# A change to a kernel

A Trainium2 kernel in raw Bass. Each change is traced through the code before it is run; then its result is given, and at the end why.

## The inputs

From the reference program:

~~~python
kernel_name = 'mk_decoder_preln_d2_seqx_r8_edf5b8'
~~~

The reference program's inputs, by name, type and shape:

~~~text
x: float32 [64, 64, 128]
ctx_1024: float32 [64, 64, 128]
L0_attn_wq: float32 [128, 128]
L0_attn_bq: float32 [128]
L0_attn_wk: float32 [128, 128]
L0_attn_bk: float32 [128]
L0_attn_wv: float32 [128, 128]
L0_attn_bv: float32 [128]
L0_attn_wo: float32 [128, 128]
L0_attn_bo: float32 [128]
L0_xattn_igate_kernel: float32 [384, 4]
L0_xattn_igate_bias: float32 [4]
L0_xattn_fgate_kernel: float32 [384, 4]
L0_xattn_fgate_bias: float32 [4]
L0_xattn_outnorm_scale: float32 [128]
L0_ffn_sW1: float32 [1, 128, 512]
L0_ffn_sb1: float32 [1, 512]
L0_ffn_sW2: float32 [1, 512, 128]
L0_ffn_sb2: float32 [1, 128]
L0_ffn_rW1: float32 [15, 128, 256]
L0_ffn_rb1: float32 [15, 256]
L0_ffn_rW2: float32 [15, 256, 128]
L0_ffn_rb2: float32 [15, 128]
L0_ffn_gW: float32 [128, 15]
L0_ffn_gb: float32 [15]
L1_attn_Wq: float32 [128, 128]
L1_attn_Wk: float32 [128, 128]
L1_attn_Wv: float32 [128, 128]
L1_attn_Wo: float32 [128, 128]
L1_xattn_gamma_x: float32 [128]
L1_xattn_beta_x: float32 [128]
L1_xattn_gamma_l: float32 [128]
L1_xattn_beta_l: float32 [128]
L1_xattn_Wq: float32 [128, 512]
L1_xattn_Wkv: float32 [128, 1024]
L1_xattn_Wo: float32 [512, 128]
L1_ffn_phi: float32 [128, 64, 32]
L1_ffn_W: float32 [64, 128, 128]
L1_ffn_b: float32 [64, 128]
~~~

## The kernel

This version passes the check below. Parts that the changes do not touch are left out, as marked.

~~~python
from contextlib import ExitStack
import numpy as np
import concourse.bass as bass
from concourse import mybir
from concourse.alu_op_type import AluOpType as ALU
ACT = mybir.ActivationFunctionType
F32 = mybir.dt.float32
BF16 = mybir.dt.bfloat16
F32R = mybir.dt.float32r
AX = mybir.AxisListType.X
P = 128
B, S, D = 64, 64, 128
NT = B * S // P
PER = P // S
# ... lines 15 to 60 left out
def load_and_norm(nc, g, io):
# ... lines 62 to 64 left out
    with Mem(nc, "ld") as m:
        ctx = m.sb("ctx", [P, R, D])
# ... lines 67 to 69 left out
        xn = m.sb("xn", [P, R, D])
        cn = m.sb("cn", [P, R, D])
# ... lines 72 to 157 left out
class Norm:
    def __init__(self, m, g, levels, x_made, keep=False):
# ... lines 160 to 164 left out
        self.xn = m.sb("n_xn", [P, 2, levels, D])
# ... lines 166 to 222 left out
def attention(nc, g, io, layer):
# ... lines 224 to 226 left out
    with Mem(nc, f"at{layer}") as m:
# ... lines 228 to 232 left out
        if rope:
            table = m.sb("table", [P, 4, S])
            cols = m.sb("cols", [P, 5])
            bo = m.sb("bo", [P, D])
            loads += [(table[:, :, :], io["c_rope8"].rearrange("p (a s) -> p a s", a=4)), (cols[:, :], io["w0_cols"]),
                      (bo[:, :], io["w0_bo"].rearrange("(a d) -> a d", a=1).to_broadcast([P, D]))]
# ... lines 239 to 248 left out
        p_qk, p_v, p_o, p_y = m.ps("p_qk"), m.ps("p_v"), m.ps("p_o"), m.ps("p_y")
        p_s = [m.ps(f"p_s{i}") for i in range(2)]
# ... lines 251 to 254 left out
        s_done, maxed, exped, centred, c_exped = (m.sem(n) for n in ("s_done", "maxed", "exped", "centred", "c_exped"))
        summed, inverted, probs_ready = m.sem("summed"), m.sem("inverted"), m.sem("probs_ready")
# ... lines 257 to 269 left out
        def _(pe):
# ... lines 271 to 273 left out
            def turn(t, u):
# ... lines 275 to 285 left out
                if has(k):
# ... lines 287 to 291 left out
                    pe.matmul(p_y[:, 0:D], oT[:, u % 2, :], w["wo"][:, :], start=True, stop=True).then_inc(y_done, 1)
# ... lines 293 to 327 left out
                if has(k):
                    if has(t - 2):
                        pe.wait_ge(x_made, t - 1)
                    norm.pe_transpose(pe, k, v, p_y[:, P:2 * P])
                k, v = t + 2, (u + 2) % R
                if has(k):
                    pe.wait_ge(q_ready, k + 1)
                    pe.wait_ge(kblk_ready, k + 1)
                    for hf in range(2):
                        if has(k - 1):
                            pe.wait_ge(centred if hf else exped, k)
                        pe.matmul(p_s[hf][:, :], pick[:, :], bias[:, hf * half:(hf + 1) * half], start=True, stop=False)
                        for b in range(PER):
                            mm = pe.matmul(p_s[hf][S * b:S * b + S, :], qT[:, v, b * S:(b + 1) * S],
# ... lines 342 to 345 left out
        def _(dve):
            dve.memset(vblk[:, :, :, :, :], 0.0).then_inc(zeroed, 1)
            dve.wait_ge(consts_in, 16 * len(loads))
            def turn(t, u):
                k, v = t + 1, (u + 1) % R
                if has(k):
                    scores = [p_s[hf][:, :].rearrange("p (h k) -> p h k", h=HH) for hf in range(2)]
# ... lines 353 to 359 left out
                    dve.tensor_tensor(pr[:, v, half:].rearrange("p (h k) -> p h k", h=HH), scores[1],
                                      col_bc(small[:, v, 0, HH:NH], S), ALU.add).then_inc(centred, 1)
                k = t - 2
                if has(k):
# ... lines 364 to 368 left out
                    dve.tensor_tensor(x, p_y[:, 0:D], x, ALU.add).then_inc(x_made, 1)
# ... lines 370 to 373 left out
                if has(k):
                    dve.wait_ge(c_exped, k + 1)
                    dve.tensor_reduce(small[:, v, 1, HH:NH], pr[:, v, half:].rearrange("p (h k) -> p h k", h=HH), AX, ALU.add).then_inc(summed, 1)
# ... lines 377 to 388 left out
                if has(k):
                    dve.wait_ge(summed, k + 1)
# ... lines 391 to 428 left out
        def _(act):
            act.wait_ge(consts_in, 16 * len(loads))
            act.wait_ge(zeroed, 1)
            def turn(t, u):
# ... lines 433 to 441 left out
                if has(k):
# ... lines 443 to 445 left out
                    for h in range(HH):
                        op = act.activation(pr[:, v, h * S:(h + 1) * S], p_s[0][:, h * S:(h + 1) * S], ACT.Exp,
                                            bias=small[:, v, 0, h:h + 1], accum_out=small[:, v, 1, h:h + 1])
                    op.then_inc(exped, 1)
                    act.wait_ge(centred, k + 1)
# ... lines 451 to 482 left out
                if has(t - 2 - levels):
                    norm.act_copy(act, t - 2 - levels, p_y[:, P:2 * P])
            turns(act, turn, first, last, R, head=2, tail=2)
MH, MD = 4, 32
def mlstm(nc, g, io, keep=True):
    R = 4
    W = MH * S
    with Mem(nc, "ml") as m:
        wg = m.sb("wg", [P, 3, 2 * MH])
        bg = m.sb("bg", [P, 2 * MH])
        same, tri = m.sb("same", [P, P]), m.sb("tri", [P, P])
        diag, causal = m.sb("diag", [P, S]), m.sb("causal", [P, S])
        scale = m.sb("scale", [P, D])
        gate_loads = [(wg[:, a, :], io["w_mgates"][a * D:(a + 1) * D, :]) for a in range(3)]
        loads = [(bg[:, :], io["w_mbias"].rearrange("(a d) -> a d", a=1).to_broadcast([P, 2 * MH])),
                 (same[:, :], io["c_same"]), (tri[:, :], io["c_tri"]), (diag[:, :], io["c_diag"]), (causal[:, :], io["c_causal"]),
                 (scale[:, :], io["w_mscale"].rearrange("(a d) -> a d", a=1).to_broadcast([P, D]))]
# ... lines 500 to 710 left out
        def _(act):
# ... lines 712 to 717 left out
            def turn(t, u):
# ... lines 719 to 747 left out
                if has(k):
# ... lines 749 to 752 left out
                    act.activation(hs[:, v].rearrange("p h d -> p (h d)"), p_h[v][:, 0:D], ACT.Copy).then_inc(h_copied, 1)
# ... lines 754 to 762 left out
def experts(nc, g, io):
# ... lines 764 to 768 left out
    with Mem(nc, "ff") as m:
        b1, b2 = m.sb("b1", [P, NC_FF]), m.sb("b2", [NE + 1, D])
# ... lines 771 to 774 left out
        w1h, w2h = m.sb("w1h", [P, NC_FF, P], F32R), m.sb("w2h", [P, NC_FF, D], F32R)
        w1l, w2l = m.sb("w1l", [P, NC_FF, P], F32R), m.sb("w2l", [P, NC_FF, D], F32R)
# ... lines 777 to 808 left out
        p_y, p_t, p_n, p_q = m.ps("p_y"), m.ps("p_t"), m.ps("p_n"), m.ps("p_q")
        consts_in, zeroed = m.sem("consts_in"), m.sem("zeroed")
        w1_done, gelud, scaled, h_used, b_done = (m.sem(n) for n in ("w1_done", "gelud", "scaled", "h_used", "b_done"))
        y_done, y_copied, yt_done, x_made = (m.sem(n) for n in ("y_done", "y_copied", "yt_done", "x_made"))
# ... lines 813 to 849 left out
        def _(pe):
            pe.wait_ge(consts_in, 16 * len(loads))
            pe.wait_ge(zeroed, 3)
            def turn(t, u):
                on, nxt, old = live(t), live(t + 1), live(t - 1)
                def second(t, u, c):
                    wait_split(pe, t, c)
                    q = slot(u, c)
                    pe.matmul(p_y[:, :], w2h[:, c, :], hh[:, q, :], start=c == 0, stop=False)
                    pe.matmul(p_y[:, :], w2h[:, c, :], hl[:, q, :], start=False, stop=False)
                    pe.matmul(p_y[:, :], w2l[:, c, :], hh[:, q, :], start=False, stop=False).then_inc(h_used, 1)
                for c in range(NC_FF):
                    if on:
# ... lines 863 to 882 left out
                        if c == LAG and live(t - 1):
                            pe.wait_ge(y_copied, t)
                        if c >= LAG:
                            second(t, u, c - LAG)
                    if old and c < LAG:
                        second(t - 1, (u - 1) % R, NC_FF - LAG + c)
                        if c == LAG - 1:
                            pe.matmul(p_y[:, :], b2[:, :], gT[:, (u - 1) % R, :], start=False, stop=True).then_inc(y_done, 1)
# ... lines 891 to 909 left out
                    if c == AT_YT and old:
                        pe.wait_ge(y_copied, t)
# ... lines 912 to 1007 left out
        def _(act):
# ... lines 1009 to 1016 left out
            def turn(t, u):
                on, nxt, old = live(t), live(t + 1), live(t - 1)
                for c in range(NC_FF):
# ... lines 1020 to 1027 left out
                    if c == LAG and old:
# ... lines 1029 to 1031 left out
                        act.activation(yT[:, :], p_y[:, :], ACT.Copy).then_inc(y_copied, 1)
# ... lines 1033 to 1064 left out
def cross_attention(nc, g, io):
    R = 4
    K = 2 * S
    with Mem(nc, "xa") as m:
        wq, wk, wks, wv = (m.sb(n, [P, XH * XD]) for n in ("wq", "wk", "wks", "wv"))
        wo = m.sb("wo", [P, XU, D])
# ... lines 1071 to 1084 left out
        p_s = [m.ps(f"p_s{i}") for i in range(2)]
        p_t, p_o, p_y = m.ps("p_t"), m.ps("p_o"), m.ps("p_y")
# ... lines 1087 to 1107 left out
        def _(pe):
# ... lines 1109 to 1111 left out
            def scores(k, v, b):
# ... lines 1113 to 1117 left out
                for i in range(XU):
                    mm = pe.matmul(p_s[b][:, i * K:(i + 1) * K], qblk[:, v, i, b, :, :].rearrange("p h q -> p (h q)"),
# ... lines 1120 to 1129 left out
            def turn(t, u):
# ... lines 1131 to 1178 left out
                if has(t - 1):
                    norm.pe_transpose(pe, t - 1, (u - 1) % 2, p_y[:, P:2 * P])
                if has(t):
# ... lines 1182 to 1185 left out
                    for i in range(XU):
                        mm = pe.matmul(p_y[:, 0:D], oT[:, u % 2, i, :], wo[:, i, :], start=i == 0, stop=i == XU - 1)
# ... lines 1188 to 1190 left out
        def _(dve):
# ... lines 1192 to 1196 left out
            def greatest(k, v, b):
                if has(k):
# ... lines 1199 to 1201 left out
                    dve.tensor_reduce(sm[:, v, b, 0, :], p_s[b][:, :].rearrange("p (i k) -> p i k", i=XU), AX, ALU.max,
# ... lines 1203 to 1209 left out
            def turn(t, u):
# ... lines 1211 to 1232 left out
                if has(t - 1):
# ... lines 1234 to 1236 left out
                    dve.tensor_tensor(x, p_y[:, 0:D], x, ALU.add).then_inc(x_made, 1)
# ... lines 1238 to 1260 left out
        def _(act):
# ... lines 1262 to 1265 left out
            def exps(k, v, b):
                if has(k):
# ... lines 1268 to 1270 left out
                    for i in range(XU):
                        act.activation(pr[:, v, b, i, :], p_s[b][:, i * K:(i + 1) * K], ACT.Exp, bias=sm[:, v, b, 0, i:i + 1],
                                       accum_out=sm[:, v, b, 1, i:i + 1]).then_inc(exped, 1)
            def turn(t, u):
# ... lines 1275 to 1285 left out
                        act.activation(kT[:, v, 2 * i:2 * i + 2, :, 1, :].rearrange("p i b k -> p (i b) k"),
                                       pj[1 + i][:, :].rearrange("p (n c k) -> p n c k", c=2, k=S)[:, :, 1, :], ACT.Copy).then_inc(k_lat, 1)
                    if has(t - 2):
                        act.wait_ge(pv_done, t - 1)
                    for b in range(PER):
                        act.wait_ge(v_done, PER * k + b + 1)
                        act.activation(vv[:, (u + 2) % 4, b, :], pj[1 + b][:, :], ACT.Copy).then_inc(v_ready, 1)
                k, v = t + 1, (u + 1) % 2
                for b in range(PER):
                    if has(t):
                        act.wait_ge(pt_done, PER * t + b + 1)
                        if has(t - 2):
                            act.wait_ge(pv_done, t - 1)
                        act.activation(pT[:, u % 2, b].rearrange("p i k -> p (i k)"), p_t[:, :], ACT.Copy).then_inc(pt_copied, 1)
                exps(t + 1, (u + 1) % 2, 0)
                if has(t):
                    act.wait_ge(pv_done, t + 1)
                    if has(t - 2):
                        act.wait_ge(y_done, t - 1)
                    act.activation(oT[:, u % 2].rearrange("p i q -> p (i q)"), p_o[:, :], ACT.Copy).then_inc(oT_copied, 1)
                if has(t - 1):
                    norm.act_copy(act, t - 1, p_y[:, P:2 * P])
                exps(t + 1, (u + 1) % 2, 1)
            turns(act, turn, first, last, R)
SN, SP = 64, 32
CW = 256
CN = CW // SP
CQ = CW // P
CHUNKS = SN * SP // CW
TU = 2
UNITS = NT // TU
NU = CHUNKS * UNITS
LOWEST = -3e38
PIECES = 8
def phi_chunks(io):
    return io["L1_ffn_phi"].rearrange("d n p -> d (n p)").rearrange("d (c s) -> c d s", c=CHUNKS)
def soft_experts(nc, g, io, out):
    LEAD_LOGITS, LEAD_COMB, LEAD_EXP, LEAD_TURN, LEAD_NORM = 18, 10, 9, 9, 1
    RING_L, RING_C = 36, 20
    E1 = D + 2
    phi_d = phi_chunks(io)
    x_kept = nc.dram_tensor("x_kept", (P, NT, D), F32, kind="Internal").ap()
    w_d = io["w_soft"].rearrange("c d n e -> c d (n e)")
    b_d = io["L1_ffn_b"].rearrange("(c j i) e -> c i j e", c=CHUNKS, i=P // SP)
    out_d = out.rearrange("(t b) s d -> (b s) t d", b=PER)
    xnT = g["xnT"]
    with Mem(nc, "sm") as m:
        combT = m.sb("combT", [P, RING_C, CQ, TU, P])
        logits = m.sb("logits", [P, RING_L, TU, CW])
        acc = m.sb("acc", [P, NT, D + 1])
        xn = m.sb("xn", [P, NT, D])
        phi, w, wb = g["phi"], m.sb("w", [P, 2, CN, D]), m.sb("wb", [P, 2, CQ, D])
        fold = m.sb("fold", [P, P])
        top, peak, other = m.sb("top", [P, TU, CW]), m.sb("peak", [P, 2, CW]), m.sb("other", [S, CW])
        zsum, rz = m.sb("zsum", [P, 2, TU, CW]), m.sb("rz", [P, CW])
        comb = m.sb("comb", [P, 2, TU, CW])
        sT = m.sb("sT", [P, 2, TU, PER, CW])
        yy = m.sb("yy", [P, 2, TU * PER, CQ, E1])
        rmax, nmax, decay = m.sb("rmax", [P, 2, NT]), m.sb("nmax", [P, CHUNKS + 1, NT]), m.sb("decay", [P, CHUNKS, NT])
        total = m.sb("total", [P, NT])
        p_l = [m.ps(f"p_l{i}") for i in range(2)]
        p_s = [m.ps(f"p_s{i}") for i in range(2)]
        p_y = [m.ps(f"p_y{i}") for i in range(2)]
        p_o = [m.ps(f"p_o{i}") for i in range(2)]
        fold_in, x_in, kept, stored = m.sem("fold_in"), m.sem("x_in"), m.sem("kept"), m.sem("stored")
        phi_in, w_in = m.sems("phi_in", 2), m.sems("w_in", 2)
        set_up, xt_done, xt_copied = m.sem("set_up"), m.sem("xt_done"), m.sem("xt_copied")
        l_done, row_maxed, topped, l_copied = (m.sem(n) for n in ("l_done", "row_maxed", "topped", "l_copied"))
        peak_step, nmax_made, decay_made, decayed = (m.sem(n) for n in ("peak_step", "nmax_made", "decay_made", "decayed"))
        combed, turned, turn_copied = m.sem("combed"), m.sem("turned"), m.sem("turn_copied")
        centred, exped, summed, z_done, rz_made, normed = (
            m.sem(n) for n in ("centred", "exped", "summed", "z_done", "rz_made", "normed"))
        s_done, s_copied, y_done, y_copied, o_done, acc_made = (
            m.sem(n) for n in ("s_done", "s_copied", "y_done", "y_copied", "o_done", "acc_made"))
        total_made, averaged, out_made = m.sem("total_made"), m.sem("averaged"), m.sem("out_made")
        used = range(min(USED), max(USED) + 1)
        USED.clear()
        x_back = xnT[:, :].rearrange("p (t d) -> p t d", d=D)
        def pair(i, lead):
            p = i + lead
# ... lines 1366 to 1371 stand in the diff
        steps = range(-LEAD_LOGITS, NU // 2 + 1)
        with nc.Block() as block:
            @block.sync
            def _(sync):
                sync.sem_clear(used)
        with nc.Block() as block:
            @block.sync
            def _(sync):
                def phi_load(c):
                    sync.wait_ge(l_done, UNITS * (c - 1))
                    sync.dma_start(phi[:, c % 2, :], phi_d[c]).then_inc(phi_in[c % 2], 16)
                def w_load(c):
                    if c >= 2:
                        sync.wait_ge(y_done, 2 * UNITS * (c - 1))
                        sync.wait_ge(y_copied, 2 * UNITS * (c - 1))
                    sync.dma_start(w[:, c % 2, :, :].rearrange("p n e -> p (n e)"), w_d[c]).then_inc(w_in[c % 2], 16)
                    for i in range(P // SP):
                        sync.dma_start(wb[SP * i:SP * (i + 1), c % 2, :, :],
                                       b_d[c:c + 1, i, :, :].to_broadcast([SP, CQ, D])).then_inc(w_in[c % 2], 16)
                sync.dma_start(x_kept[:, :, :], g["xs"][:, :, :]).then_inc(kept, 16)
                sync.dma_start(fold[:, :], io["c_fold"]).then_inc(fold_in, 16)
                w_load(0)
                w_load(1)
                for c in range(2, CHUNKS + 2):
                    if c < CHUNKS:
                        phi_load(c)
                    if 4 <= c:
                        w_load(c - 2)
                sync.wait_ge(l_done, NU)
                sync.wait_ge(xt_done, NT // 4)
                sync.wait_ge(kept, 16)
                sync.dma_start(x_back, x_kept[:, :, :]).then_inc(x_in, 16)
                n = UNITS // PIECES
                for i in range(PIECES):
                    tiles = slice(i * n * TU, (i + 1) * n * TU)
                    sync.wait_ge(out_made, (i + 1) * n * TU)
                    sync.dma_start(out_d[:, tiles, :], acc[:, tiles, 0:D]).then_inc(stored, 16)
                sync.wait_ge(stored, 16 * PIECES)
            @block.tensor
            def _(pe):
                for i in steps:
                    c = fold_of(i)
                    if c is not None:
                        if c == 0:
                            pe.wait_ge(fold_in, 16)
                        pe.wait_ge(summed, UNITS * (c + 1))
                        pe.wait_ge(l_copied, min(2 * (i + LEAD_LOGITS), NU))
                        for a in range(TU):
                            mm = pe.matmul(p_l[1][:, 0:CW], fold[:, :], zsum[:, c % 2, a, :], start=a == 0, stop=a == TU - 1)
                        mm.then_inc(z_done, 1)
                    for j in pair(i, 0):
                        bank = (p_s, p_o)[j % 2]
                        if j == 0:
# ... lines 1425 to 1431 stand in the diff
                        for a in range(TU):
                            for b in range(PER):
                                half = slice(b * S, (b + 1) * S)
                                mm = pe.matmul(bank[b][:, a * CW:(a + 1) * CW], xn[half, (j % UNITS) * TU + a, :],
                                               logits[half, j % RING_L, a, :], start=True, stop=True)
                        mm.then_inc(s_done, 1)
                    for h in range(2):
                        for j in pair(i, LEAD_LOGITS)[h:h + 1]:
                            c, u = parts(j)
                            if u == 0 and c >= 2:
                                pe.wait_ge(phi_in[c % 2], 16 * (c // 2))
                            if j > 1:
                                pe.wait_ge(l_copied, j - 1)
                            if h == 1 and fold_of(i) is not None:
                                pe.wait_ge(rz_made, fold_of(i) + 1)
                            for a in range(TU):
                                t = u * TU + a
                                mm = pe.matmul(p_l[h][:, a * CW:(a + 1) * CW], xnT[:, t * P:(t + 1) * P], phi[:, c % 2, :], start=True, stop=True)
                            mm.then_inc(l_done, 1)
                        for j in pair(i, LEAD_TURN)[h:h + 1]:
                            pe.wait_ge(combed, j + 1)
# ... lines 1453 to 1459 stand in the diff
                                                      comb[:, j % 2, a, q * P:(q + 1) * P], g["ident"][:, :])
                            mm.then_inc(turned, 1)
                    n = i + LEAD_LOGITS
                    if n < NT // 4:
                        bank = (p_s + p_o)[n % 4]
                        if n >= 4:
                            pe.wait_ge(xt_copied, n - 3)
                        for q in range(4):
                            t = 4 * n + q
                            mm = pe.transpose(bank[:, q * P:(q + 1) * P], xnT[:, t * P:(t + 1) * P], g["ident"][:, :])
                        mm.then_inc(xt_done, 1)
                    for j in pair(i, 0):
                        c, u = parts(j)
# ... lines 1473 to 1487 stand in the diff
                        pe.wait_ge(y_copied, 2 * (j + 1))
                        for a in range(TU):
                            for q in range(CQ):
                                for b in range(PER):
                                    mm = pe.matmul(p_o[j % 2][b * S:(b + 1) * S, a * E1:a * E1 + D + 1], combT[:, j % RING_C, q, a, b * S:(b + 1) * S],
                                                   yy[:, j % 2, a * PER + b, q, 0:D + 1], start=q == 0, stop=q == CQ - 1)
                        mm.then_inc(o_done, 1)
            @block.vector
            def _(dve):
                def add_up(j):
                    c, u = parts(j)
                    dve.wait_ge(o_done, j + 1)
                    if u == 0:
                        dve.wait_ge(decayed, c + 1)
                    if c > 0:
                        dve.wait_ge(acc_made, TU * (j - UNITS + 1))
                    for a in range(TU):
                        t = u * TU + a
                        dve.scalar_tensor_tensor(acc[:, t, :], acc[:, t, :], decay[:, c, t:t + 1], p_o[j % 2][:, a * E1:a * E1 + D + 1],
                                                 ALU.mult, ALU.add).then_inc(acc_made, 1)
                    if c == CHUNKS - 1:
                        tiles = slice(u * TU, (u + 1) * TU)
                        dve.wait_ge(acc_made, TU * (j + 1))
                        dve.reciprocal(total[:, tiles], acc[:, tiles, D:D + 1].rearrange("p t a -> p (t a)")).then_inc(total_made, 1)
                        if u == 0:
                            dve.wait_ge(x_in, 16)
                        dve.wait_ge(total_made, u + 1)
                        for a in range(TU):
                            t = u * TU + a
                            dve.scalar_tensor_tensor(acc[:, t, 0:D], acc[:, t, 0:D], total[:, t:t + 1], x_back[:, t, :],
                                                     ALU.mult, ALU.add).then_inc(out_made, 1)
                dve.memset(nmax[:, 0, :], -LOWEST).then_inc(set_up, 1)
                dve.memset(acc[:, :, :], 0.0).then_inc(set_up, 1)
                dve.memset(yy[:, :, :, :, D:D + 1], 1.0).then_inc(set_up, 1)
                dve.wait_ge(set_up, 3)
                for i in steps:
                    for j in pair(i, -1)[1:]:
                        add_up(j)
                    c = fold_of(i)
                    if c is not None:
                        dve.wait_ge(z_done, c + 1)
                        if c > 0:
                            dve.wait_ge(normed, UNITS * c)
                        dve.reciprocal(rz[:, :], p_l[1][:, 0:CW]).then_inc(rz_made, 1)
                    for j in pair(i, LEAD_NORM):
                        dve.wait_ge(rz_made, j // UNITS + 1)
# ... lines 1534 to 1539 stand in the diff
                        dve.wait_ge(l_done, j + 1)
                        if u == 0 and c >= 2:
                            dve.wait_ge(nmax_made, c - 1)
# ... lines 1543 to 1549 stand in the diff
                            dve.tensor_tensor(top[:, :, :], both, top[:, :, :], ALU.max).then_inc(topped, 1)
                        if u == UNITS - 1:
                            pk = peak[:, c % 2, :]
                            dve.wait_ge(row_maxed, j + 1)
                            if c > 0:
                                dve.wait_ge(nmax_made, c)
                            dve.tensor_tensor(nmax[:, c + 1, :], nmax[:, c, :], rmax[:, c % 2, :], ALU.min).then_inc(nmax_made, 1)
                            dve.wait_ge(topped, j + 1)
                            if c >= 2:
                                dve.wait_ge(centred, UNITS * (c - 1))
# ... lines 1560 to 1571 stand in the diff
                            if j == 0:
                                dve.wait_ge(kept, 16)
                            dve.tensor_copy(combT[:, j % RING_C, :, :, :].rearrange("p q a t -> p (q a t)"), p_y[j % 2][:, :]).then_inc(turn_copied, 1)
                    for j in pair(i, 0):
                        c, u = parts(j)
                        for a in range(TU):
                            dve.wait_ge(y_done, 2 * j + a + 1)
# ... lines 1579 to 1585 stand in the diff
            @block.gpsimd
            def _(pool):
                for i in steps:
                    for j in pair(i, LEAD_EXP):
                        c, u = parts(j)
                        z = zsum[:, c % 2, :, :]
                        pool.wait_ge(exped, j + 1)
                        if u == 0:
                            if c >= 2:
                                pool.wait_ge(z_done, c - 1)
                            pool.tensor_copy(z, logits[:, j % RING_L, :, :]).then_inc(summed, 1)
                        else:
                            pool.wait_ge(summed, j)
                            pool.tensor_tensor(z, z, logits[:, j % RING_L, :, :], ALU.add).then_inc(summed, 1)
# ... lines 1600 to 1609 stand in the diff
                    act.wait_ge(centred, j + 1)
                    here = logits[:, j % RING_L, :, :].rearrange("p a s -> p (a s)")
                    act.activation(here, here, ACT.Exp).then_inc(exped, 1)
                def turn_copy(j):
                    if j >= UNITS:
                        act.wait_ge(turned, j + 1)
                        if j >= RING_C:
                            act.wait_ge(o_done, j - RING_C + 1)
                        act.activation(combT[:, j % RING_C, :, :, :].rearrange("p q a t -> p (q a t)"), p_y[j % 2][:, :], ACT.Copy).then_inc(turn_copied, 1)
                for i in steps:
                    for j in pair(i, LEAD_EXP)[:1]:
                        exp_here(j)
                    for j in pair(i, 0):
                        act.wait_ge(s_done, j + 1)
                        if j >= 2:
                            act.wait_ge(y_done, 2 * (j - 1))
                        for b in range(PER):
                            act.activation(sT[:, j % 2, :, b, :], (p_s, p_o)[j % 2][b][:, :].rearrange("p (a s) -> p a s", a=TU), ACT.Copy).then_inc(s_copied, 1)
                    for j in pair(i, LEAD_TURN)[:1]:
                        turn_copy(j)
                    for j in pair(i, LEAD_EXP)[1:]:
                        exp_here(j)
                    for j in pair(i, LEAD_TURN)[1:]:
                        turn_copy(j)
                    for j in pair(i, LEAD_COMB):
                        c, u = parts(j)
                        if u == 0:
                            act.wait_ge(nmax_made, c + 1)
                            act.wait_ge(decay_made, c + 1)
                            act.activation(decay[:, c, :], decay[:, c, :], ACT.Exp).then_inc(decayed, 1)
                        act.wait_ge(l_copied, j + 1)
                        if j >= 2:
                            act.wait_ge(turned, j - 1)
                        for a in range(TU):
                            t = u * TU + a
                            op = act.activation(comb[:, j % 2, a, :], logits[:, j % RING_L, a, :], ACT.Exp, bias=nmax[:, c + 1, t:t + 1])
                        op.then_inc(combed, 1)
                    n = i + LEAD_LOGITS
                    if n < NT // 4:
                        act.wait_ge(xt_done, n + 1)
                        act.activation(xn[:, 4 * n:4 * n + 4, :].rearrange("p t d -> p (t d)"), (p_s + p_o)[n % 4][:, :], ACT.Copy).then_inc(xt_copied, 1)
                    for j in pair(i, LEAD_LOGITS):
                        act.wait_ge(topped, j + 1)
                        if j >= RING_L:
                            act.wait_ge(s_done, j - RING_L + 1)
                        act.activation(logits[:, j % RING_L, :, :].rearrange("p a s -> p (a s)"), p_l[j % 2][:, :], ACT.Copy).then_inc(l_copied, 1)
def program(nc, io, out):
    USED.clear()
    with Mem(nc, "g") as m:
        g = {}
        g["ident"] = m.sb("ident", [P, P])
        g["gbx"] = m.sb("gbx", [P, 2])
        g["gbl"] = m.sb("gbl", [P, 2])
        g["neghalf"] = m.sb("neghalf", [P, 4])
        g["eps"] = m.sb("eps", [P, 4])
        g["gate"] = m.sb("gate", [P, GATES])
        g["carries"] = 0
        g["xnT"] = m.sb("xnT", [P, NT * P])
        g["phi"] = m.sb("phi", [P, 2, CW])
        with Mem(nc, "early") as early:
            g["xs"] = early.sb("xs", [P, NT, D])
            g["ctxT"] = early.sb("ctxT", [P, NT * P])
            g["cnT"] = early.sb("cnT", [P, NT * P])
            load_and_norm(nc, g, io)
            attention(nc, g, io, 0)
            mlstm(nc, g, io)
            clear_semaphores(nc)
            experts(nc, g, io)
            attention(nc, g, io, 1)
            clear_semaphores(nc)
            cross_attention(nc, g, io)
        soft_experts(nc, g, io, out)
def shape_constants():
    p = np.arange(P)
    k = np.arange(S)
    later = k[None, :] > (p % S)[:, None]
    c = {"c_ident": np.eye(P)}
    c["c_heads"] = (p // HD)[:, None] == np.arange(NH)[None, :]
    c["c_causal"] = np.where(later, -1e9, 0.0)
    slopes = (2.0 ** (-8.0 * np.arange(1, NH + 1) / NH)).astype(np.float32)
# ... lines 1690 to 1726 left out
def kernel(**inputs):
# ... lines 1728 to 1733 left out
    swap = np.arange(D) ^ 1
# ... lines 1735 to 1753 left out
    arrays["w_soft"] = a["L1_ffn_W"].reshape(CHUNKS, CN, D, D).transpose(0, 2, 1, 3)
# ... lines 1755 to 1758 left out
    out = nc.dram_tensor("out_x", (B, S, D), F32, kind="ExternalOutput").ap()
# ... lines 1760 to 1762 left out
~~~

## The check

Each version is built for the chip and then run in the instruction-level simulator with its race detector on. The run must end, and the outputs must be finite and agree with the reference within bounds. A version can fail by a data race, a semaphore race, a deadlock, NaN or inf, wrong values, a read of memory that it has not written, or a refusal by the build. The simulator fills memory that was never written with NaN and refuses most reads of bytes that still belong to an earlier tile. The race detector takes semaphore waits and drains, with what follows from them, as order. Queue order serves between TensorE's matmuls and transposes, except in the row-tile case below; on another engine it does not order a compute instruction's write after an earlier compute instruction's read, whatever the distance. It also counts as data races, when nothing orders them, two engines on one PSUM bank and 32-partition quadrant, reads included; two matmuls from different row tiles of one tiling mode into one bank and quadrant; and two Pool instructions in which different Q7 cores both read or both write the same 16 partitions, the cores being counted from each operand's start partition. A wait on an engine's compute instruction covers its earlier compute instructions. Most reads of SBUF or PSUM bytes last written under another tensor's name are refused, padding included.

## Change 1, to the kernel above

~~~diff
--- before.py
+++ after.py
@@ -1366,6 +1366,8 @@
             return (2 * p, 2 * p + 1) if 0 <= p < NU // 2 else ()
         def parts(j):
             return j // UNITS, j % UNITS
+        def chunk_start(i, lead):
+            return [j // UNITS for j in pair(i, lead) if j % UNITS == 0]
         def fold_of(i):
             p = i + LEAD_NORM
             return p * 2 // UNITS if 0 <= p < NU // 2 and p * 2 % UNITS == 0 else None
@@ -1425,7 +1427,7 @@
                             pe.wait_ge(xt_copied, NT // 4)
                         if j % 2 == 0:
                             if j > 0:
-                                pe.wait_ge(s_copied, 2 * (j - 1))
+                                pe.wait_ge(y_copied, 2 * j)
                         elif j > 1:
                             pe.wait_ge(acc_made, TU * (j - 1))
                         pe.wait_ge(normed, j + 1)
@@ -1453,7 +1455,7 @@
                             if j > 1:
                                 pe.wait_ge(turn_copied, j - 1)
                             if i > 0:
-                                pe.wait_ge(y_copied, 4 * min(i, NU // 2))
+                                pe.wait_ge(y_copied, 4 * (i - 1) + 2)
                             for q in range(CQ):
                                 for a in range(TU):
                                     mm = pe.transpose(p_y[h][:, (q * TU + a) * P:(q * TU + a + 1) * P],
@@ -1473,15 +1475,14 @@
                         if u == 0:
                             pe.wait_ge(w_in[c % 2], 16 * (1 + P // SP) * (c // 2 + 1))
                         pe.wait_ge(s_copied, 2 * (j + 1))
-                        pe.wait_ge(turn_copied, min(2 * (i + LEAD_TURN) + 2, NU))
                         for a in range(TU):
-                            if j > 0:
-                                pe.wait_ge(y_copied, 2 * (j - 1) + a + 1)
+                            if j % 2 == 0:
+                                pe.wait_ge(turn_copied, min(2 * (i + LEAD_TURN) + a + 1, NU))
                             for b in range(PER):
                                 for q in range(CQ):
                                     for k in range(P // SP):
                                         n_ = (P // SP) * q + k
-                                        mm = pe.matmul(p_y[a][SP * k:SP * (k + 1), (b * CQ + q) * D:(b * CQ + q + 1) * D],
+                                        mm = pe.matmul((p_y, p_s)[j % 2][a][SP * k:SP * (k + 1), (b * CQ + q) * D:(b * CQ + q + 1) * D],
                                                        sT[:, j % 2, a, b, n_ * SP:(n_ + 1) * SP], w[:, c % 2, n_, :], start=True, stop=True)
                             mm.then_inc(y_done, 1)
                     for j in pair(i, 0):
@@ -1534,6 +1535,10 @@
                         dve.wait_ge(summed, j + 1)
                         here = logits[:, j % RING_L, :, :]
                         dve.tensor_tensor(here, here, row_bc(rz[:, :], TU), ALU.mult).then_inc(normed, 1)
+                    for c in chunk_start(i, LEAD_COMB):
+                        pk = peak[:, c % 2, :]
+                        dve.wait_ge(peak_step, 4 * c + 2)
+                        dve.tensor_tensor(pk[0:S, :], pk[0:S, :], other[:, :], ALU.max).then_inc(peak_step, 1)
                     for j in pair(i, LEAD_LOGITS):
                         c, u = parts(j)
                         both = p_l[j % 2][:, :].rearrange("p (a s) -> p a s", a=TU)
@@ -1543,7 +1548,7 @@
                         dve.tensor_reduce(rmax[:, c % 2, u * TU:(u + 1) * TU], both, AX, ALU.max, negate=True).then_inc(row_maxed, 1)
                         if u == 0:
                             if c > 0:
-                                dve.wait_ge(peak_step, 4 * c)
+                                dve.wait_ge(peak_step, 4 * c - 3)
                             dve.tensor_copy(top[:, :, :], both).then_inc(topped, 1)
                         else:
                             dve.wait_ge(topped, j)
@@ -1560,12 +1565,6 @@
                             dve.tensor_tensor(pk, top[:, 0, :], top[:, 1, :], ALU.max).then_inc(peak_step, 1)
                             dve.wait_ge(nmax_made, c + 1)
                             dve.tensor_tensor(decay[:, c, :], nmax[:, c + 1, :], nmax[:, c, :], ALU.subtract).then_inc(decay_made, 1)
-                            dve.wait_ge(peak_step, 4 * c + 1)
-                            dve.tensor_copy(other[:, :], pk[S:P, :]).then_inc(peak_step, 1)
-                            dve.wait_ge(peak_step, 4 * c + 2)
-                            dve.tensor_tensor(pk[0:S, :], pk[0:S, :], other[:, :], ALU.max).then_inc(peak_step, 1)
-                            dve.wait_ge(peak_step, 4 * c + 3)
-                            dve.tensor_copy(pk[S:P, :], pk[0:S, :]).then_inc(peak_step, 1)
                     for j in pair(i, LEAD_TURN):
                         if j < UNITS:
                             dve.wait_ge(turned, j + 1)
@@ -1579,7 +1578,7 @@
                             if j >= 2:
                                 dve.wait_ge(o_done, j - 1)
                             dve.tensor_tensor(yy[:, j % 2, a * PER:(a + 1) * PER, :, 0:D],
-                                              p_y[a][:, :].rearrange("p (b q e) -> p b q e", b=PER, q=CQ),
+                                              (p_y, p_s)[j % 2][a][:, :].rearrange("p (b q e) -> p b q e", b=PER, q=CQ),
                                               wb[:, c % 2, :, :].unsqueeze(1).to_broadcast([P, PER, CQ, D]), ALU.add).then_inc(y_copied, 1)
                     for j in pair(i, 0)[:1]:
                         add_up(j)
@@ -1600,10 +1599,22 @@
                     for j in pair(i, LEAD_COMB):
                         c, u = parts(j)
                         if u == 0:
+                            pk = peak[:, c % 2, :]
+                            pool.wait_ge(peak_step, 4 * c + 3)
+                            if c > 0:
+                                pool.wait_ge(summed, UNITS * c)
+                            pool.tensor_copy(pk[S:P, :], pk[0:S, :]).then_inc(peak_step, 1)
                             pool.wait_ge(peak_step, 4 * (c + 1))
                         pool.wait_ge(combed, j + 1)
                         here = logits[:, j % RING_L, :, :]
                         pool.tensor_tensor(here, here, row_bc(peak[:, c % 2, :], TU), ALU.subtract).then_inc(centred, 1)
+                    for c in chunk_start(i + 1, LEAD_COMB):
+                        pk = peak[:, c % 2, :]
+                        pool.wait_ge(peak_step, 4 * c + 1)
+                        if c > 0:
+                            pool.wait_ge(centred, UNITS * c)
+                        pool.tensor_copy(other[:, :], pk[S:P, :]).then_inc(peak_step, 1)
+                        pool.wait_ge(peak_step, 4 * c + 2)
             @block.scalar
             def _(act):
                 def exp_here(j):
~~~

### Trace

1. The hunks in order:
 - A helper `chunk_start(i, lead)` is added.
 - The even-j wait before the s matmuls in `p_s` changes from `s_copied` to `y_copied, 2 * j`.
 - The wait before the turn transposes into `p_y[h]` becomes `y_copied, 4 * (i - 1) + 2`.
 - The y matmuls go to `p_y` for even j and `p_s` for odd j. `turn_copied` is waited per `a` on even j only, and the per-`a` `y_copied` wait goes.
 - DVE gets the half-peak max at `chunk_start(i, LEAD_COMB)`, before the logits loop.
 - The `top` reuse wait becomes `4 * c - 3`.
 - Three DVE peak steps with their waits are removed.
 - The yy add reads `p_s` on odd j.
 - Pool gets two copies, on `peak` and `other`, with `peak_step` increments.

2. Constants: NT=32, UNITS=16, CHUNKS=8, NU=128, and steps run -18..64. Chunk c begins at pair 8c. Logits of its last unit fall at i=8c-11, and the comb of its first unit at i=8c-10. `chunk_start(i, LEAD_COMB)` yields c at 8c-10. Pool's `i + 1` form yields it at 8c-11, so -11 for c=0 and 45 for c=7, all inside `steps`.

3. The peak chain for chunk c:
 - DVE at 8c-11 writes pk (count 4c+1).
 - Pool at the end of 8c-11 waits 4c+1 and copies `other` (4c+2).
 - DVE at 8c-10 waits 4c+2 and does the max (4c+3).
 - Pool at 8c-10 waits 4c+3 and copies pk[S:P] (4c+4), then waits `4 * (c + 1)` before the subtract.

 Every read of `other` and pk therefore has a wait after its writer. `other` is overwritten for c only after Pool waited 4(c-1)+3, which is the DVE read.

4. Could DVE's pk for chunk c+1 increment before Pool's 4c+4? Its printed wait `centred, UNITS * (c - 1)`, taken for c+1, gives only 16c, which covers chunks up to c-1, so that line alone does not close it. A longer path does:
 - Pool's 4c+4 precedes `centred` 16c+1.
 - ACT at 8c-9 waits that in `exp_here(16c)`, then issues later `l_copied` increments.
 - PE's logits matmul j=16c+31 waits `l_copied, j - 1` = 16c+30, whose copy is at ACT step 8c-4.
 - DVE waits `l_done` 16c+32 before pk.

 For c=0 the wait is `centred` 1 at step -9, and the path is the same. The counts of `peak_step` are thus totally ordered, although two engines raise it.

5. `top`: the u==0 copy of chunk c overwrites what pk of c-1 read. That op is count 4(c-1)+1 = 4c-3, exactly the wait. The removed waits also ordered DVE's own earlier ops. `rmax` still has `nmax_made, c - 1`, `rz` has `normed`, and the pk overwrite has `centred` 16(c-1), which covers the subtracts of c-2. No reuse rested on the removed lines.

6. Pool cores: the copy of pk[S:P] to `other` reads partitions 64-127 with cores 0-3, while the subtract reads them with cores 4-7. The Trainium skill says consecutive Pool instructions are no barrier between cores. Before that copy stands `centred, UNITS * c`: at 8c-11 the last subtract is j=16c-1, so 16c covers every earlier Pool instruction. After it stands the 4c+2 wait. Before the second copy stands `summed, UNITS * c`: the sums at 8c-10 are j=16c-2 and 16c-1. After it stands 4(c+1). At c=0 the first copy has no earlier sum or subtract. Both sides are closed, and the operands are SBUF fp32 starting at 0 and 64.

7. A cycle? DVE at 8c-10 needs Pool through 8c-11, which needs `combed` 16c from ACT at 8c-11. That needs `turned` 16c-2 from PE at 8c-11, whose waits are `y_copied` of step 8c-12, `turn_copied`, `combed`, `l_copied`, `normed`, and at most `acc_made` of the same step. All of these stand before DVE's chunk-start line at 8c-10. ACT's `topped` wait at 8c-10 comes after its COMB work. Nothing waits backwards.

8. `p_s` in step i: s of j=2i writes both banks, ACT reads them, and y of j=2i+1 writes them after `s_copied, 2 * (j + 1)` = 4i+4, beyond 4i+2. DVE reads them and raises `y_copied` to 4i+4. The next even s, j=2i+2, waits `2 * j` = 4i+4. At i=0 `xt_copied, NT // 4` clears the early transposes. The removed `s_copied` wait is implied, since PE waited a larger value before the previous y. At i=63 the same numbers hold (252, 256).

9. `p_y` in step i: turn transposes j=2(i+9)+h wait 4(i-1)+2 = 4i-2, the full count for y of even j=2i-2, both banks. The y of j=2i waits `turn_copied` 2(i+9)+a+1, the copy out of `p_y[a]`. At i=0 these are 19 and 20; at i=54 they are 127 and 128; from i=55 the `min` gives 128, and there the s wait of 4i orders the previous even y. Odd y no longer touches `p_y`, so its dropped wait guards nothing.

10. `turn_copied` changes owner at j=16. PE's h=1 waits `rz_made` at i=-1, which follows DVE's copy of j=15 at step -2. The new waits begin at 19, after that point, with ACT increments in queue order.

11. Shapes and tiling: `(b * CQ + q) * D` reaches 512 columns, one bank of `p_s`. Each y matmul has K=128, start and stop, so clearing written-bits costs nothing. The s matmuls use 64-row tiles, one bank per b, and waits separate them from y. The DVE add has one PSUM input. `yy` reuse keeps `o_done, j - 1`. `p_o` keeps `acc_made`, with s_copied 4i+4 ahead of the o matmuls.

12. No fault was found. The riskiest new access is Pool's write of pk[S:P] and its increment 4c+4 against the next chunk's DVE pk. It is closed by `act.wait_ge(centred, j + 1)` through `l_copied` and `l_done`. The forecast is a pass; the remaining risk lies in the long ordering chain and in lines left out.

Verdict before the run: it passes the check (chance of passing: 86 in 100).

### Result

The version passed the check. It also gave the right result on a Trainium2 chip.

## Why change 1 passed

A near version failed with a data race:

~~~text
RaceCondition: Serialization hazard (Pool instruction with Q7 core 4 reading SBUF partitions 64-79 then Pool instruction with Q7 core 0 reading SBUF partitions 64-79): the earlier instruction is Pool instruction #1205 and engine Pool is only synchronized with Pool instructions through #1202 when the current instruction issues; two Q7 cores both reading, or both writing, the same 16 SBUF partitions at the same time can corrupt data and hang the Pool engine (seen on trn2 hardware). Make the Pool engine wait for the earlier instruction's completion before it issues the current one.
Earlier instruction:
[cut]
~~~

From that version to this one:

~~~diff
--- before.py
+++ after.py
@@ -1602,4 +1602,6 @@
                             pk = peak[:, c % 2, :]
                             pool.wait_ge(peak_step, 4 * c + 3)
+                            if c > 0:
+                                pool.wait_ge(summed, UNITS * c)
                             pool.tensor_copy(pk[S:P, :], pk[0:S, :]).then_inc(peak_step, 1)
                             pool.wait_ge(peak_step, 4 * (c + 1))
@@ -1610,5 +1612,8 @@
                         pk = peak[:, c % 2, :]
                         pool.wait_ge(peak_step, 4 * c + 1)
+                        if c > 0:
+                            pool.wait_ge(centred, UNITS * c)
                         pool.tensor_copy(other[:, :], pk[S:P, :]).then_inc(peak_step, 1)
+                        pool.wait_ge(peak_step, 4 * c + 2)
             @block.scalar
             def _(act):
~~~

The easiest place to break is Pool's new copy `pool.tensor_copy(other[:, :], pk[S:P, :])`. Its input starts at partition 64, so Q7 core 0 reads partitions 64-79. Pool's full-width subtracts and sums start at 0, so there core 4 reads them. Two cores on one 16-partition group may not both read, or both write, at the same time. That rule comes from the message; a skill page adds only that consecutive Pool instructions are no barrier between cores.

The near version's message has core 4 reading 64-79 first and core 0 second. Only the copy into `other` reads 64-79 with core 0: the other copy reads `pk[0:S, :]`. The earlier instruction is not named; it is likely a subtract, the last Pool work before that copy. `peak_step` did not cover it: Pool was synchronized through #1202, and #1205 was still open.

`pool.wait_ge(centred, UNITS * c)` closes this. At step 8c-11 the last subtract is j=16c-1, so 16c covers all earlier Pool work. `pool.wait_ge(peak_step, 4 * c + 2)` guards the reverse order against the next sums. `pool.wait_ge(summed, UNITS * c)` guards the second copy, whose output puts core 0 on 64-79, against sums through j=16c-1. Leaving out only one of the three was not run.

The trace in hindsight. The forecast was right. Step 6 decided it: it set cores 0-3 of the copy against cores 4-7 of the subtract on partitions 64-127 and found the wait on each side of both copies. Recounted, the last subtract at 8c-11 is j=16c-1 and the sums at 8c-10 are 16c-2 and 16c-1, so both waits of 16c are exact. The `peak_step` path in step 4 and the bank counts in steps 8 and 9 (4i+4, 4i-2, 19 and 20) also hold. The passing run agrees with the long ordering chain that step 12 left as a risk, and the chip run gave the right result.

To carry over. When a copy whose operand starts at partition 64 moves to Pool among full-width Pool instructions, count each operand's Q7 cores from its start partition. Check for a completion wait on both sides, even where the two instructions share no bytes or only read.
